# A change to a kernel

A Trainium2 kernel in raw Bass. Each change is traced through the code before it is run; then its result is given, and at the end why.

## The inputs

From the reference program:

~~~python
kernel_name = 'mk_decoder_preln_d2_seqx_r8_a91ad9'
~~~

The reference program's inputs, by name, type and shape:

~~~text
x: float32 [4, 256, 256]
itok_BxS_13_99985: int32 [4, 256]
ctx_2048: float32 [4, 256, 256]
L0_attn_Wq: float32 [256, 256]
L0_attn_bq: float32 [256]
L0_attn_Wk: float32 [64, 256]
L0_attn_bk: float32 [64]
L0_attn_Wv: float32 [64, 256]
L0_attn_bv: float32 [64]
L0_attn_Wo: float32 [256, 256]
L0_attn_bo: float32 [256]
L0_ffn_gate_w: float32 [8, 256]
L0_ffn_w1: float32 [8, 256, 352]
L0_ffn_w2: float32 [8, 176, 256]
L0_ffn_sw1: float32 [176, 256]
L0_ffn_sw2: float32 [176, 256]
L0_ffn_sw3: float32 [256, 176]
L1_attn_in_proj_w: float32 [2112, 256]
L1_attn_conv1d_weight: float32 [1536, 1, 4]
L1_attn_conv1d_bias: float32 [1536]
L1_attn_z_bias: float32 [512]
L1_attn_D: float32 [64]
L1_attn_out_proj_w: float32 [256, 512]
L1_ffn_gate_weight: float32 [8, 256]
L1_ffn_gate_up_weights: float32 [8, 352, 256]
L1_ffn_down_weights: float32 [8, 256, 176]
L1_ffn_shared_gate_up: float32 [704, 256]
L1_ffn_shared_down: float32 [256, 352]
~~~

## The kernel

This version passes the check below. Parts that the changes do not touch are left out, as marked.

~~~python
from contextlib import ExitStack
import numpy as np
import concourse.bass as bass
from concourse import mybir
ALU = mybir.AluOpType
ACT = mybir.ActivationFunctionType
AX = mybir.AxisListType
F32 = mybir.dt.float32
BF16 = mybir.dt.bfloat16
I32 = mybir.dt.int32
U32 = mybir.dt.uint32
P = 128
B, L, D = 4, 256, 256
TOK = B * L
NT = L // P
KD = D // P
EPS = 1e-5
NH, HD = 16, 16
NKV = 4
QSCALE = HD ** -0.5
NEG = -1e30
SLOTS = 6
KQ = SLOTS * HD
VW = 32
VOCAB, E0 = 12500, 4
PER_EXPERT = VOCAB // E0
NE, FE = 8, 176
HALF = TOK // 2
TH = HALF // P
ROUTED = NE * FE // P
SHARED = {"C": 2, "F": 3}
WCOLS = KD * 2 * P + D
DI, NS, NG, NV = 512, 64, 8, 64
PV = DI // NV
CONV = DI + 2 * NG * NS
CT = CONV // P
KS = 4
NB = 12
HG = 4
NHG = NV // HG
RR = 3 + 3 * HG
RA = HG // 2 * 3 * NHG
def schedule(stages):
    steps = []
    after = {s: stages[i + 1] if i + 1 < len(stages) else None for i, s in enumerate(stages)}
    def norm(s, b):
        if after[s] is not None:
            steps.append(("ln", after[s], b))
    def turn(s, b):
        if s is not None and s != "E":
            steps.append(("lt", s, b))
# ... lines 52 to 55 left out
    for s in stages:
        steps.append(("switch", s, 0))
        nxt = after[s]
# ... lines 59 to 110 left out
        elif s in "CF":
# ... lines 112 to 125 left out
        elif s == "D":
            def prep(u):
                return [("dz", s, u), ("dt", s, u), ("acum", s, u), ("at", s, u), ("xt", s, u)]
            for i in range(CT // 2):
                steps.append(("din", s, (0, i)))
            steps.extend(prep(0))
            steps.append(("cb", s, 0))
            while late:
                turn(*late.pop(0))
            for u in range(B * NT):
                b, c = divmod(u, NT)
                ahead = []
                if b + 1 < B:
                    ahead += [("din", s, (b + 1, 3 * c + i)) for i in range(3)]
                if u + 1 < B * NT:
                    ahead += prep(u + 1)
                cut = -(-len(ahead) // 4)
                for q in range(4):
                    steps.append(("ssd", s, (u, q)))
                    steps.extend(ahead[q * cut:(q + 1) * cut])
                if u + 1 < B * NT:
                    steps.append(("cb", s, u + 1))
                steps.append(("state", s, u))
                steps.append(("dy", s, u))
                if c == NT - 1:
                    norm(s, b)
                    if b:
                        turn(nxt, b - 1)
            late.append((nxt, B - 1))
    return steps
def number(steps):
    at = {r: {} for r in "TVAOGWY"}
    def fill(ring, *key):
        at[ring][key] = len(at[ring])
    for kind, s, i in steps:
        if kind in ("lt", "m_t", "gate", "cw_t", "acum", "at", "dy"):
# ... lines 162 to 191 left out
        if kind in ("b_y", "moe_y"):
# ... lines 193 to 203 left out
        if kind == "ssd":
            for k in range(4):
                fill("A", kind, s, i[0], 4 * i[1] + k)
# ... lines 207 to 216 left out
def decoder(nc, A, out, stages="ABCDEF"):
    steps = schedule(stages)
    at = number(steps)
    with ExitStack() as ctx:
        def sb(name, shape, dt=F32):
            return ctx.enter_context(nc.sbuf_tensor("s_" + name, shape, dt))
        def ps(name):
            return ctx.enter_context(nc.psum_tensor(name, [P, 512], F32))
        def sem(name):
            return ctx.enter_context(nc.semaphore(name))
        bank = [ps(f"bank{i}") for i in range(8)]
        V = bank[0:2]
        AR = [bank[2], bank[3], bank[6]]
        O = bank[4:6]
        T = bank[7]
        G = bank[0:4]
        CW = bank[4]
        Y = bank[5:7]
# ... lines 235 to 242 left out
        ident = sb("ident", [P, P])
        identb = sb("identb", [P, P], BF16)
        masks = sb("masks", [P, 2 * P], BF16)
        maskt = sb("maskt", [P, P], BF16)
        ctxn = sb("ctxn", [P, B * NT, D])
        wqkv = sb("wqkv", [P, KD, 384])
        wo = sb("wo", [P, KD, D])
# ... lines 250 to 252 left out
        ctxT = sb("ctxT", [P, E0, KD, D])
        mask = sb("mask", [P, E0, TOK], BF16)
        NW = 3
        wmoe = sb("wmoe", [P, NW, WCOLS])
# ... lines 257 to 274 left out
        ARENA = 23600
        arena = sb("arena", [P, ARENA])
        at_ = [0]
        def cut(words, dt=F32, parts=P):
            a = arena[0:parts, at_[0]:at_[0] + words]
            at_[0] += words
            assert at_[0] <= ARENA, at_
            return a if dt is F32 else a.bitcast(dt)
        QT = cut(2 * NH * L // 2, BF16).rearrange("p (c h q) -> p c h q", c=2, h=NH)
        KT = cut(2 * NH * L // 2, BF16).rearrange("p (c h q) -> p c h q", c=2, h=NH)
# ... lines 285 to 290 left out
        MT = cut(L // 2, BF16, 2 * NH)
        NPT = 4
        PT = cut(NPT * 512).rearrange("p (c n) -> p c n", c=NPT)
# ... lines 294 to 301 left out
        NA = 3
# ... lines 303 to 307 left out
        NRAW = 2
# ... lines 309 to 311 left out
        zs = cut(2 * DI).rearrange("p (c n) -> p c n", c=2)
# ... lines 313 to 316 left out
        AT = cut(2 * P // 2, BF16, RA).rearrange("p (i s) -> p i s", i=2)
        nAT = cut(2 * P // 2, BF16, RA).rearrange("p (i s) -> p i s", i=2)
        rows_s = cut(NHG * HG * P // 2, BF16, RR).rearrange("p (j g s) -> p j g s", j=HG, g=NHG)
        rows_z = cut(NHG * P // 2, BF16, RR).rearrange("p (g z) -> p g z", g=NHG)
        Xt = cut(2 * DI).rearrange("p (c n) -> p c n", c=2)
        Bt = cut(DI)
        XD = cut(DI)
        Du = cut(2 * DI).rearrange("p (c n) -> p c n", c=2)
        CBs = cut(NG * P).rearrange("p (g s) -> p g s", g=NG)
        NM = 3
        M = cut(NM * 512).rearrange("p (c n) -> p c n", c=NM)
        stt = cut(NG // 2 * NS).rearrange("p (g n) -> p g n", g=NG // 2)
        yo = cut(DI)
        yf = cut(DI)
        yfT = cut(DI).rearrange("p (k q) -> p k q", k=DI // P)
        def sems(names):
            return [sem(n) for n in names.split()]
        x_in, const_in, attn_in, ctx_in, tok_in, gate_in, mix_in, hot_in = sems(
            "x_in const_in attn_in ctx_in tok_in gate_in mix_in hot_in")
# ... lines 336 to 338 left out
        t_full, t_read, v_full, v_read, a_full, a_read, o_read = sems(
            "t_full t_read v_full v_read a_full a_read o_read")
# ... lines 341 to 351 left out
        ap_ready, decin_ready, dec_ready, rows_landed = sems("ap_ready decin_ready dec_ready rows_landed")
        du_ready, xd_ready, m_ready, m_used, yf_ready = sems("du_ready xd_ready m_ready m_used yf_ready")
# ... lines 354 to 356 left out
        def ln_index(s, b):
            return first[s] * B + b
        def attn_index(s, b):
            return attns.index(s) * B + b
        def xn_of(s, b):
            if s == "E":
                k = sum(t < s for t in turned) % 2
                return xnT[:, k].rearrange("p k t -> p (k t)").rearrange("p (n d) -> p n d", d=D)[:, NT * b:NT * b + NT, :]
            return xn[:, ln_index(s, b) % 2]
        def xnT_of(s):
            return xnT[:, turned.index(s) % 2]
        def added(s, b):
            if s in "AE":
                return attn_added, attn_index(s, b) + 1
            if s in "BCF":
                return y_read, at["Y"][s, b] + 1
            return v_read, at["V"]["dy", s, NT * b + 1] + 1
        def previous(s):
            return added(stages[first[s] - 1], B - 1)
        def on_pool(pair):
            return False
        def ssd_on_pool(hg):
            return hg % 4 == 3
# ... lines 380 to 382 left out
        def row(name, n):
            return A[name].rearrange("(a n) -> a n", a=1).to_broadcast([P, n])
        block = ctx.enter_context(nc.Block())
        m_pool = sem("m_pool")
        def g_other(s):
            return sum(k[0] == "b_h" for k in at["G"])
        def conv(eng, e, s, i, ready):
            b, j = i
            n = b * (CT // 2) + j
            r = raw[:, n % NRAW]
            eng.wait_ge(a_read, at["A"]["din", s, b, j] + 1)
            if b >= 2:
                eng.wait_ge(v_read, at["V"]["dy", s, NT * (b - 2) + 1] + 1)
# ... lines 396 to 408 left out
        def conv_index(i):
            b, j = i
            mine = [on_pool(q) == on_pool(j) for q in range(CT // 2)]
            return b * sum(mine) + sum(mine[:j])
        def decayed(eng, e, s, i, mine):
            u, q = i
            for hg in range(4 * q, 4 * q + 4):
                if ssd_on_pool(hg) != mine:
                    continue
                k = NHG * u + hg
                if hg < 4:
                    eng.wait_ge(v_read, at["V"]["cb", s, u, 1] + 1)
                eng.wait_ge(a_read, at["A"]["ssd", s, u, hg] + 1)
                m = M[:, k % NM, :].rearrange("p (h z) -> p h z", h=HG)
                e.tensor_tensor(m, m, CBs[:, hg // (NV // NG):NG:NG // HG, :],
                                ALU.mult).then_inc(m_sem(hg), 1)
        def m_sem(hg):
            return m_pool if ssd_on_pool(hg) else m_ready
        def m_value(u, hg):
            mine = [ssd_on_pool(q) == ssd_on_pool(hg) for q in range(NHG)]
            return u * sum(mine) + sum(mine[:hg + 1])
        def silu(act, a, s, m):
            b, j = divmod(m, CT // 2)
            act.wait_ge(conv_pool if on_pool(j) else conv_dve, KS * (conv_index((b, j)) + 1))
            v = xs[:, b % 2, 2 * j:2 * j + 2, :]
            a.activation(v, v, ACT.Silu).then_inc(xs_ready, 1)
        def moe_half(s, hf):
            return 2 * (s == "F" and "C" in first) + hf
        def stage_of(ring, key):
            return key[0] if ring == "Y" else key[1]
        def w_all(s):
            return 2 * (SHARED[s] + ROUTED)
        def stack_end(k, t):
            s = attns[k // B]
            return at["A"]["stack_t", s, k % B, t, 2 if s == "A" else 3]
        @block.sync
        def _(sp):
# ... lines 446 to 464 left out
            for kind, s, i in steps:
# ... lines 466 to 477 left out
                elif kind == "switch" and s == "D":
                    if first[s]:
                        sp.wait_ge(*previous(s))
                    sp.dma_start(rows_s[3:RR, :, :, :], A["onehot"]).then_inc(hot_in, 16)
                    sp.dma_start(rows_z[0:3, :, :], A["ones3"]).then_inc(hot_in, 16)
                elif kind == "moe" and i[1] < SHARED[s] + ROUTED:
                    k = at["G"]["moe", s, i[0], i[1]] - g_other(s)
                    if k >= NW:
                        sp.wait_ge(w_used, k - NW + 1)
                    sp.dma_start(wmoe[:, k % NW, :], A["w" + s][i[1]]).then_inc(w_in[k % NW], 16)
                elif kind == "at":
                    sp.wait_ge(t_read, at["T"]["at", s, i] + 1)
                    if i:
                        sp.wait_ge(a_full, at["A"]["ssd", s, i - 1, NHG - 1] + 1)
                    for j in range(HG):
                        h = 3 * NHG * (j % 2)
                        sp.dma_start(rows_s[0:3, j, :, :], AT[h:h + 3 * NHG, j // 2, :]).then_inc(rows_landed, 16)
                    for h in range(2):
                        sp.dma_start(rows_z[3 + 6 * h:9 + 6 * h, :, :], nAT[:, h, :]).then_inc(rows_landed, 16)
# ... lines 497 to 503 left out
        def _(pool):
            g = nc.gpsimd
            own = [0]
            def link(ins):
                own[0] += 1
                ins.then_inc(pl, 1)
                pool.wait_ge(pl, own[0])
            link(g.memset(mhalf[:, :], -0.5))
            for kind, s, i in steps:
# ... lines 513 to 553 left out
                elif kind == "switch" and s == "D":
                    if first[s]:
                        pool.wait_ge(*previous(s))
                    g.memset(raw[:, :, :, 0:KS - 1], 0.0).then_inc(raw_cleared, 1)
                    pool.wait_ge(raw_cleared, 1)
                elif kind == "din" and on_pool(i[1]):
                    conv(pool, g, s, i, conv_pool)
# ... lines 561 to 573 left out
                elif kind == "xt":
# ... lines 575 to 577 left out
                    if i >= 2:
                        pool.wait_ge(yf_ready, i - 1)
                    g.tensor_tensor(Du[:, c, :].rearrange("p (h w) -> p h w", w=PV),
                                    Xt[:, c, :].rearrange("p (h w) -> p h w", w=PV),
                                    dtb[:, c, 7, :].unsqueeze(2).to_broadcast([P, NV, PV]), ALU.mult).then_inc(du_ready, 1)
                    if c == 0:
                        pool.wait_ge(dec_ready, i + 1)
# ... lines 585 to 592 left out
        def _(act):
            a = nc.scalar
            own = [0]
            def link(ins):
                own[0] += 1
                ins.then_inc(ac, 1)
                act.wait_ge(ac, own[0])
            def start(s):
                if first[s]:
                    act.wait_ge(*previous(s))
            for kind, s, i in steps:
# ... lines 604 to 628 left out
                elif kind == "pv":
# ... lines 630 to 633 left out
                    if p >= NPT:
                        kk, jj = divmod(p - NPT, NB)
                        act.wait_ge(pv_used, 8 * kk + 1 + (jj if jj < 4 else 4 + (jj - 4) // 2))
                    a.activation(PT[:, p % NPT, :], AR[n % 3][:, :], ACT.Exp).then_inc(a_read, 1)
                elif kind == "y_t":
                    b, q = i
# ... lines 640 to 687 left out
                elif kind == "dz":
                    if i % NT == 0:
                        silu(act, a, s, i // NT * (CT // 2) + CT // 2 - 1)
                    act.wait_ge(t_full, at["T"]["dz", s, i] + 1)
                    if i >= 2:
                        act.wait_ge(du_ready, i - 1)
                    a.copy(dtb[:, i % 2, 0, :], T[:, 0:NV]).then_inc(t_read, 1)
                    act.wait_ge(v_read, at["V"]["dz", s, i] + 1)
                    if i >= 2:
# ... lines 697 to 718 left out
                elif kind == "xt":
                    n = at["A"]["xt", s, i, 0]
                    act.wait_ge(a_full, n + 1)
                    if i >= 2:
                        act.wait_ge(m_used, NHG * (i - 1))
                        act.wait_ge(du_ready, i - 1)
                    a.copy(Xt[:, i % 2, :], AR[n % 3][:, :]).then_inc(a_read, 1)
                    if i % 2 == 0:
                        n = at["A"]["xt", s, i, 1]
                        act.wait_ge(a_full, n + 1)
                        if i:
                            act.wait_ge(t_full, at["T"]["state", s, i - 2] + 1)
                        a.copy(Bt, AR[n % 3][:, :]).then_inc(a_read, 1)
                elif kind == "ssd":
                    u, q = i
                    for hg in range(4 * q, 4 * q + 4):
                        n = at["A"]["ssd", s, u, hg]
                        k = NHG * u + hg
                        act.wait_ge(a_full, n + 1)
                        if k >= NM:
                            act.wait_ge(m_used, k - NM + 1)
                        a.activation(M[:, k % NM, :], AR[n % 3][:, :], ACT.Exp).then_inc(a_read, 1)
                elif kind == "state" and i % 2 == 0:
                    act.wait_ge(t_full, at["T"]["state", s, i] + 1)
                    if i:
                        act.wait_ge(v_full, at["V"]["state", s, i - 1, 1] + 1)
                    a.copy(stt[:, :, :], T[:, 0:NG // 2 * NS].rearrange("p (g n) -> p g n", g=NG // 2)).then_inc(t_read, 1)
                elif kind == "dy":
                    act.wait_ge(t_full, at["T"]["dy", s, i] + 1)
                    if i:
                        act.wait_ge(v_full, at["V"]["dy", s, i - 1] + 1)
                    a.copy(yfT[:, :, :], T[:, :].rearrange("p (k q) -> p k q", k=DI // P)).then_inc(t_read, 1)
        @block.tensor
        def _(pe):
            mm = nc.tensor.matmul
            tr = nc.tensor.transpose
            def t_bank(*key):
                if at["T"][key]:
                    pe.wait_ge(t_read, at["T"][key])
                return T
            def v_bank(*key):
                n = at["V"][key]
                if n >= 2:
                    pe.wait_ge(v_read, n - 1)
                return V[n % 2]
            def a_bank(*key):
                n = at["A"][key]
                if n >= 3:
                    pe.wait_ge(a_read, n - 2)
                return AR[n % 3]
            def o_bank(*key):
                n = at["O"][key]
                if n >= 2:
                    pe.wait_ge(o_read, n - 1)
                return O[n % 2]
            def scan(s, u, hg):
                pe.wait_ge(m_sem(hg), m_value(u, hg))
                k = NHG * u + hg
                bk = O[at["O"]["ssd", s, u] % 2]
                for h in range(HG):
                    head = NHG * h + hg
                    ins = mm(bk[:, head * PV:(head + 1) * PV], M[:, k % NM, h * P:(h + 1) * P],
                             Xt[:, u % 2, head * PV:(head + 1) * PV], start=True, stop=True)
                ins.then_inc(m_used, 1)
            pe.wait_ge(const_in, 64)
            for kind, s, i in steps:
                if kind == "switch":
# ... lines 786 to 799 left out
                    if s == "D":
                        pe.wait_ge(mix_in, 96)
                        pe.wait_ge(hot_in, 32)
# ... lines 803 to 884 left out
                    def values(j):
                        q, h4 = (0, j) if j < 4 else (1, j - 4)
                        kept = [12 * ka + j] if q == 0 else [12 * ka + 4 + 2 * h4, 12 * ka + 5 + 2 * h4]
                        bk = O[at["O"]["pv", s, i, q] % 2]
                        if h4 == 0:
                            o_bank("pv", s, i, q)
                        pe.wait_ge(a_read, at["A"]["pv", s, i, j if q == 0 else 5 + 2 * h4] + 1)
                        for kt in range(q + 1):
                            for h in range(4 * h4, 4 * h4 + 4):
                                g = h // (NH // NKV) if s == "A" else h
                                c32 = slice(VW * (h % 4), VW * (h % 4) + VW)
                                ins = mm(bk[c32, h4 * P:(h4 + 1) * P], vaug[:, ka % 3, kt, g, :],
                                         PT[:, kept[kt] % NPT, (h % 4) * P:(h % 4 + 1) * P],
                                         start=(kt == 0), stop=(kt == q), skip_group_check=True)
                        ins.then_inc(pv_used, 1)
# ... lines 900 to 906 left out
                elif kind == "y_t":
# ... lines 908 to 1046 left out
                elif kind == "cb":
                    b, c = divmod(i, NT)
                    for par in range(2):
                        bk = v_bank("cb", s, i, par)
                        rows = slice(NS * par, NS * par + NS)
                        for g2_ in range(NG // 2):
                            ins = mm(bk[:, g2_ * P:(g2_ + 1) * P], xs[rows, b % 2, 4 + g2_, c * P:(c + 1) * P],
                                     xs[rows, b % 2, 8 + g2_, c * P:(c + 1) * P], start=True, stop=True)
                        ins.then_inc(v_full, 1)
                elif kind == "ssd":
                    u, q = i
                    if q == 0:
                        pe.wait_ge(rows_landed, 16 * 6 * (u + 1))
                        o_bank("ssd", s, u)
                        pe.wait_ge(a_read, at["A"]["xt", s, u, 0] + 1)
                    for hg in range(4 * q, 4 * q + 4):
                        bk = a_bank("ssd", s, u, hg)
                        mm(bk[:, :], identb[:, :], maskt[:, :].unsqueeze(1).to_broadcast([P, HG, P]),
                           start=True, stop=False, skip_group_check=True)
                        mm(bk[:, :], rows_z[:, hg, :], rows_s[:, :, hg, :], start=False, stop=True,
                           skip_group_check=True).then_inc(a_full, 1)
                        if hg:
                            scan(s, u, hg - 1)
                    if q == 3:
                        scan(s, u, NHG - 1)
# ... lines 1072 to 1080 left out
                elif kind == "state":
                    b = i // NT
                    pe.wait_ge(t_read, at["T"]["state", s, i - 1] + 1)
                    for par in range(2):
                        bk = v_bank("state", s, i, par)
                        rows = slice(NS * par, NS * par + NS)
                        for g2_ in range(NG // 2):
                            ins = mm(bk[:, g2_ * NS:(g2_ + 1) * NS], xs[rows, b % 2, 8 + g2_, P:L], stt[rows, g2_, :],
                                     start=True, stop=True)
                        ins.then_inc(v_full, 1)
                elif kind == "dy":
                    bk = t_bank("dy", s, i)
                    pe.wait_ge(yf_ready, i + 1)
                    for k in range(DI // P):
                        ins = tr(bk[:, k * P:(k + 1) * P], yf[:, k * P:(k + 1) * P], ident[:, :])
                    ins.then_inc(t_full, 1)
                    bk = v_bank("dy", s, i)
                    pe.wait_ge(t_read, at["T"]["dy", s, i] + 1)
# ... lines 1099 to 1102 left out
        def _(dve):
            v = nc.vector
            own = [0]
            def link(ins):
                own[0] += 1
                ins.then_inc(dv, 1)
                dve.wait_ge(dv, own[0])
            dve.wait_ge(x_in, 64)
            for kind, s, i in steps:
# ... lines 1112 to 1181 left out
                elif kind == "y_t":
# ... lines 1183 to 1331 left out
                elif kind == "cb":
                    if i:
                        dve.wait_ge(m_pool, m_value(i - 1, NHG - 1))
                    for par in range(2):
                        n = at["V"]["cb", s, i, par]
                        dve.wait_ge(v_full, n + 1)
                        v.tensor_copy(CBs[:, par:NG:2, :], V[n % 2][:, :].rearrange("p (g s) -> p g s", g=NG // 2)
                                      ).then_inc(v_read, 1)
                elif kind == "ssd":
                    decayed(dve, v, s, i, False)
                elif kind == "state" and i % 2 == 1:
                    dve.wait_ge(dec_ready, i + 1)
                    for par in range(2):
# ... lines 1345 to 1348 left out
                        for g_ in range(NG // 2):
                            ins = v.tensor_tensor(o4[:, g_], V[n % 2][:, g_ * NS:(g_ + 1) * NS].rearrange("p (h w) -> p h w", w=PV),
                                                  e4[:, g_].unsqueeze(2).to_broadcast([P, NG, PV]), ALU.mult)
                        ins.then_inc(v_read, 1)
                elif kind == "dy":
                    b, c = divmod(i, NT)
                    n = at["O"]["ssd", s, i]
                    dve.wait_ge(m_used, NHG * (i + 1))
                    dve.wait_ge(du_ready, i + 1)
                    dve.wait_ge(zs_ready, i + 1)
                    if i:
                        dve.wait_ge(t_full, at["T"]["dy", s, i - 1] + 1)
                    v.tensor_tensor(yf, O[n % 2][:, :], Du[:, c, :], ALU.add).then_inc(o_read, 1)
                    dve.wait_ge(o_read, n + 1)
                    if c:
                        dve.wait_ge(v_read, at["V"]["state", s, i, 1] + 1)
                        link(v.tensor_tensor(yf, yf, yo, ALU.add))
                    v.tensor_tensor(yf, yf, zs[:, c, :], ALU.mult).then_inc(yf_ready, 1)
                    n = at["V"]["dy", s, i]
                    dve.wait_ge(v_full, n + 1)
                    v.tensor_tensor(x[:, i, :], x[:, i, :], V[n % 2][:, 0:D], ALU.add).then_inc(v_read, 1)
def layouts(inp):
    bf = np.dtype("bfloat16")
    f = {k: np.asarray(v) for k, v in inp.items()}
    def rows(w):
        return np.ascontiguousarray(w.reshape(-1, P, w.shape[1]).transpose(1, 0, 2))
# ... lines 1375 to 1388 left out
    def tiles(gate, up, down, n):
        pad = n * P - gate.shape[1]
        gate, up = (np.pad(w, ((0, 0), (0, pad))).reshape(KD, P, n, P) for w in (gate, up))
        down = np.pad(down, ((0, pad), (0, 0))).reshape(n, P, D)
        gu = np.stack([gate, up], 3).transpose(2, 1, 0, 3, 4).reshape(n, P, 2 * KD * P)
        return np.concatenate([gu, down], 2)
    def cat(w):
        return w.transpose(1, 0, 2).reshape(D, NE * FE)
# ... lines 1397 to 1414 left out
    turn = np.tile(np.cos(theta) + np.sin(theta), (1, 2)).astype(np.float32)
    arrays["rope"] = np.ascontiguousarray(np.concatenate([np.tile(turn * np.float32(QSCALE), (1, NH)), np.tile(turn, (1, NKV))],
                                                         1).reshape(NT, P, -1).transpose(1, 0, 2))
    expert = (np.arange(ROUTED * P) // FE).reshape(ROUTED, P)
    arrays["sel"] = np.tile(expert[None] == np.arange(NE)[:, None, None], (3, 1, 1)).astype(bf)
    arrays["iota"] = np.tile(np.arange(NE, dtype=np.float32), (P, 1))
    arrays["tri"] = np.stack([-(i[:, None] <= i[None, :]).astype(np.float32), -np.ones((P, P), np.float32)], 1)
    arrays["onehot"] = np.tile(np.repeat(np.eye(HG), 3, 0)[:, :, None, None], (1, 1, NHG, P)).astype(bf)
    arrays["ones3"] = np.ones((3, NHG, P)).astype(bf)
    return arrays
def kernel(**inputs):
    import concourse.bacc as bacc
    from concourse.bass_utils import run_bass_kernel_spmd
    nc = bacc.Bacc("TRN2", target_bir_lowering=False, num_devices=1)
    arrays = layouts(inputs)
    args = {n: nc.dram_tensor(f"in_{n}", a.shape, mybir.dt.from_np(a.dtype), kind="ExternalInput").ap()
            for n, a in arrays.items()}
    out = nc.dram_tensor("out_x", (B, L, D), F32, kind="ExternalOutput").ap()
    decoder(nc, args, out)
    r = run_bass_kernel_spmd(nc, [{f"in_{n}": a for n, a in arrays.items()}], core_ids=[0])
    return r.results[0]["out_x"]
~~~

## The check

Each version is built for the chip and then run in the instruction-level simulator with its race detector on. The run must end, and the outputs must be finite and agree with the reference within bounds. A version can fail by a data race, a semaphore race, a deadlock, NaN or inf, wrong values, a read of memory that it has not written, or a refusal by the build. The simulator fills memory that was never written with NaN and refuses most reads of bytes that still belong to an earlier tile. The race detector takes semaphore waits and drains, with what follows from them, as order. Queue order serves between TensorE's matmuls and transposes, except in the row-tile case below; on another engine it does not order a compute instruction's write after an earlier compute instruction's read, whatever the distance. It also counts as data races, when nothing orders them, two engines on one PSUM bank and 32-partition quadrant, reads included; two matmuls from different row tiles of one tiling mode into one bank and quadrant; and two Pool instructions in which different Q7 cores both read or both write the same 16 partitions, the cores being counted from each operand's start partition. A wait on an engine's compute instruction covers its earlier compute instructions. Most reads of SBUF or PSUM bytes last written under another tensor's name are refused, padding included.

## Change 1, to the kernel above

~~~diff
--- before.py
+++ after.py
@@ -29,6 +29,7 @@
 TH = HALF // P
 ROUTED = NE * FE // P
 SHARED = {"C": 2, "F": 3}
+EARLY = KD * (384 + D) + E0 * KD * D + E0 * TOK // 2
 WCOLS = KD * 2 * P + D
 DI, NS, NG, NV = 512, 64, 8, 64
 PV = DI // NV
@@ -38,6 +39,7 @@
 NB = 12
 HG = 4
 NHG = NV // HG
+LAG = 2
 RR = 3 + 3 * HG
 RA = HG // 2 * 3 * NHG
 def schedule(stages):
@@ -124,33 +126,43 @@
                     norm(s, b)
                     late.append((nxt, b))
         elif s == "D":
-            def prep(u):
-                return [("dz", s, u), ("dt", s, u), ("acum", s, u), ("at", s, u), ("xt", s, u)]
+            steps.append(("dz", s, 0))
             for i in range(CT // 2):
                 steps.append(("din", s, (0, i)))
-            steps.extend(prep(0))
-            steps.append(("cb", s, 0))
+                if i < 3:
+                    steps.append((("dt", "acum", "at")[i], s, 0))
             while late:
                 turn(*late.pop(0))
-            for u in range(B * NT):
+            steps.append(("zs", s, 0))
+            steps.append(("xt", s, 0))
+            steps.append(("cb", s, 0))
+            units = B * NT
+            for u in range(units + 1):
                 b, c = divmod(u, NT)
-                ahead = []
-                if b + 1 < B:
-                    ahead += [("din", s, (b + 1, 3 * c + i)) for i in range(3)]
-                if u + 1 < B * NT:
-                    ahead += prep(u + 1)
-                cut = -(-len(ahead) // 4)
-                for q in range(4):
-                    steps.append(("ssd", s, (u, q)))
-                    steps.extend(ahead[q * cut:(q + 1) * cut])
-                if u + 1 < B * NT:
-                    steps.append(("cb", s, u + 1))
-                steps.append(("state", s, u))
-                steps.append(("dy", s, u))
-                if c == NT - 1:
-                    norm(s, b)
-                    if b:
-                        turn(nxt, b - 1)
+                beside = {}
+                if u:
+                    beside[LAG] = [("y_t", s, u - 1)]
+                    beside[LAG + 1] = [("dy_t", s, u - 1)]
+                    beside[LAG + 3] = [("dy", s, u - 1)]
+                if u < units:
+                    beside.setdefault(1, []).append(("state", s, u))
+                if u < units and b + 1 < B:
+                    for i in range(3):
+                        beside.setdefault(4 * i + 1, []).append(("din", s, (b + 1, 3 * c + i)))
+                if u + 1 < units:
+                    for hg, kind in ((4, "dz"), (5, "dt"), (8, "acum"), (10, "at"), (11, "zs"), (13, "xt"), (14, "cb")):
+                        beside.setdefault(hg, []).append((kind, s, u + 1))
+                for hg in range(NHG if u < units else LAG + 4):
+                    if u < units:
+                        steps.append(("ssd", s, (u, hg)))
+                    elif hg == 0:
+                        steps.append(("ssd_end", s, units))
+                    steps.extend(beside.get(hg, []))
+                if c == 0 and b:
+                    norm(s, b - 1)
+                    if b > 1:
+                        turn(nxt, b - 2)
+            turn(nxt, B - 2)
             late.append((nxt, B - 1))
     return steps
 def number(steps):
@@ -158,7 +170,7 @@
     def fill(ring, *key):
         at[ring][key] = len(at[ring])
     for kind, s, i in steps:
-        if kind in ("lt", "m_t", "gate", "cw_t", "acum", "at", "dy"):
+        if kind in ("lt", "m_t", "gate", "cw_t", "acum", "at", "dy_t"):
             fill("T", kind, s, i)
         if kind == "dz":
             fill("V", kind, s, i)
@@ -202,8 +214,7 @@
             for par in range(2):
                 fill("V", kind, s, i, par)
         if kind == "ssd":
-            for k in range(4):
-                fill("A", kind, s, i[0], 4 * i[1] + k)
+            fill("A", kind, s, *i)
             if i[1] == 0:
                 fill("O", kind, s, i[0])
         if kind == "state" and i % 2 == 0:
@@ -245,13 +256,14 @@
         masks = sb("masks", [P, 2 * P], BF16)
         maskt = sb("maskt", [P, P], BF16)
         ctxn = sb("ctxn", [P, B * NT, D])
-        wqkv = sb("wqkv", [P, KD, 384])
-        wo = sb("wo", [P, KD, D])
+        early = sb("early", [P, EARLY])
+        wqkv = early[:, 0:KD * 384].rearrange("p (k n) -> p k n", k=KD)
+        wo = early[:, KD * 384:KD * (384 + D)].rearrange("p (k n) -> p k n", k=KD)
         bqkv = sb("bqkv", [P, 384])
         bo = sb("bo", [P, D])
         rope = sb("rope", [P, NT, 320])
-        ctxT = sb("ctxT", [P, E0, KD, D])
-        mask = sb("mask", [P, E0, TOK], BF16)
+        ctxT = early[:, KD * (384 + D):KD * (384 + D) + E0 * KD * D].rearrange("p (e k d) -> p e k d", e=E0, k=KD)
+        mask = early[:, EARLY - E0 * TOK // 2:].bitcast(BF16).rearrange("p (e t) -> p e t", e=E0)
         NW = 3
         wmoe = sb("wmoe", [P, NW, WCOLS])
         gatew = sb("gatew", [P, 2, KD, NE])
@@ -272,7 +284,7 @@
         zb = sb("zb", [P, DI])
         dskip = sb("dskip", [P, NV])
         tri = sb("tri", [P, 2, P])
-        ARENA = 23600
+        ARENA = 27200
         arena = sb("arena", [P, ARENA])
         at_ = [0]
         def cut(words, dt=F32, parts=P):
@@ -316,14 +328,21 @@
         ap_ = cut(3 * NV // 2, BF16).rearrange("p (j m g) -> p j m g", j=HG, m=3)
         AT = cut(2 * P // 2, BF16, RA).rearrange("p (i s) -> p i s", i=2)
         nAT = cut(2 * P // 2, BF16, RA).rearrange("p (i s) -> p i s", i=2)
-        rows_s = cut(NHG * HG * P // 2, BF16, RR).rearrange("p (j g s) -> p j g s", j=HG, g=NHG)
-        rows_z = cut(NHG * P // 2, BF16, RR).rearrange("p (g z) -> p g z", g=NHG)
+        RS, RZ = NHG * HG * P // 2, NHG * P // 2
+        rows_s = [a.rearrange("p (j g s) -> p j g s", j=HG, g=NHG)
+                  for a in (cut(RS, BF16, RR), early[0:RR, 0:RS].bitcast(BF16))]
+        rows_z = [a.rearrange("p (g z) -> p g z", g=NHG)
+                  for a in (cut(RZ, BF16, RR), early[0:RR, RS:RS + RZ].bitcast(BF16))]
+        XS = NHG * P
+        xsp = [a.rearrange("p (g h j q w) -> p g h j q w", g=HG, h=NHG // HG, j=HG, w=PV)
+               for a in (cut(XS), wmoe[:, :, :].rearrange("p n w -> p (n w)")[:, 0:XS])]
+        ys = cut(DI)
         Xt = cut(2 * DI).rearrange("p (c n) -> p c n", c=2)
         Bt = cut(DI)
         XD = cut(DI)
         Du = cut(2 * DI).rearrange("p (c n) -> p c n", c=2)
-        CBs = cut(NG * P).rearrange("p (g s) -> p g s", g=NG)
-        NM = 3
+        CBs = cut(2 * NG * P).rearrange("p (c g s) -> p c g s", c=2, g=NG)
+        NM = 4
         M = cut(NM * 512).rearrange("p (c n) -> p c n", c=NM)
         stt = cut(NG // 2 * NS).rearrange("p (g n) -> p g n", g=NG // 2)
         yo = cut(DI)
@@ -350,6 +369,7 @@
         zs_ready, nab_ready, u_ready, w_ready, ln_ready, dt_ready = sems(
             "zs_ready nab_ready u_ready w_ready ln_ready dt_ready")
         ap_ready, decin_ready, dec_ready, rows_landed = sems("ap_ready decin_ready dec_ready rows_landed")
+        xsp_ready = sem("xsp_ready")
         du_ready, xd_ready, m_ready, m_used, yf_ready = sems("du_ready xd_ready m_ready m_used yf_ready")
         first = {s: i for i, s in enumerate(stages)}
         turned = [s for s in stages if s != "E"]
@@ -392,7 +412,7 @@
             r = raw[:, n % NRAW]
             eng.wait_ge(a_read, at["A"]["din", s, b, j] + 1)
             if b >= 2:
-                eng.wait_ge(v_read, at["V"]["dy", s, NT * (b - 2) + 1] + 1)
+                eng.wait_ge(v_read, at["V"]["state", s, NT * (b - 2) + 1, 1] + 1)
             for k in range(KS):
                 for h in range(2):
                     ct = 2 * j + h
@@ -411,17 +431,16 @@
             mine = [on_pool(q) == on_pool(j) for q in range(CT // 2)]
             return b * sum(mine) + sum(mine[:j])
         def decayed(eng, e, s, i, mine):
-            u, q = i
-            for hg in range(4 * q, 4 * q + 4):
-                if ssd_on_pool(hg) != mine:
-                    continue
-                k = NHG * u + hg
-                if hg < 4:
-                    eng.wait_ge(v_read, at["V"]["cb", s, u, 1] + 1)
-                eng.wait_ge(a_read, at["A"]["ssd", s, u, hg] + 1)
-                m = M[:, k % NM, :].rearrange("p (h z) -> p h z", h=HG)
-                e.tensor_tensor(m, m, CBs[:, hg // (NV // NG):NG:NG // HG, :],
-                                ALU.mult).then_inc(m_sem(hg), 1)
+            u, hg = i
+            if ssd_on_pool(hg) != mine:
+                return
+            k = NHG * u + hg
+            if hg < 4:
+                eng.wait_ge(v_read, at["V"]["cb", s, u, 1] + 1)
+            eng.wait_ge(a_read, at["A"]["ssd", s, u, hg] + 1)
+            m = M[:, k % NM, :].rearrange("p (h z) -> p h z", h=HG)
+            e.tensor_tensor(m, m, CBs[:, u % 2, hg // (NV // NG):NG:NG // HG, :],
+                            ALU.mult).then_inc(m_sem(hg), 1)
         def m_sem(hg):
             return m_pool if ssd_on_pool(hg) else m_ready
         def m_value(u, hg):
@@ -478,8 +497,11 @@
                 elif kind == "switch" and s == "D":
                     if first[s]:
                         sp.wait_ge(*previous(s))
-                    sp.dma_start(rows_s[3:RR, :, :, :], A["onehot"]).then_inc(hot_in, 16)
-                    sp.dma_start(rows_z[0:3, :, :], A["ones3"]).then_inc(hot_in, 16)
+                    sp.wait_ge(attn_in, 80)
+                    sp.wait_ge(ctx_in, 32)
+                    for c in range(2):
+                        sp.dma_start(rows_s[c][3:RR, :, :, :], A["onehot"]).then_inc(hot_in, 16)
+                        sp.dma_start(rows_z[c][0:3, :, :], A["ones3"]).then_inc(hot_in, 16)
                 elif kind == "moe" and i[1] < SHARED[s] + ROUTED:
                     k = at["G"]["moe", s, i[0], i[1]] - g_other(s)
                     if k >= NW:
@@ -487,13 +509,13 @@
                     sp.dma_start(wmoe[:, k % NW, :], A["w" + s][i[1]]).then_inc(w_in[k % NW], 16)
                 elif kind == "at":
                     sp.wait_ge(t_read, at["T"]["at", s, i] + 1)
-                    if i:
-                        sp.wait_ge(a_full, at["A"]["ssd", s, i - 1, NHG - 1] + 1)
+                    if i >= 2:
+                        sp.wait_ge(a_full, at["A"]["ssd", s, i - 2, NHG - 1] + 1)
                     for j in range(HG):
                         h = 3 * NHG * (j % 2)
-                        sp.dma_start(rows_s[0:3, j, :, :], AT[h:h + 3 * NHG, j // 2, :]).then_inc(rows_landed, 16)
+                        sp.dma_start(rows_s[i % 2][0:3, j, :, :], AT[h:h + 3 * NHG, j // 2, :]).then_inc(rows_landed, 16)
                     for h in range(2):
-                        sp.dma_start(rows_z[3 + 6 * h:9 + 6 * h, :, :], nAT[:, h, :]).then_inc(rows_landed, 16)
+                        sp.dma_start(rows_z[i % 2][3 + 6 * h:9 + 6 * h, :, :], nAT[:, h, :]).then_inc(rows_landed, 16)
             for landed, loads in ((x_in, 4), (const_in, 4), (attn_in, 5), (ctx_in, 2), (gate_in, 3), (mix_in, 6)):
                 sp.wait_ge(landed, 16 * loads)
             for b in range(B):
@@ -554,6 +576,8 @@
                 elif kind == "switch" and s == "D":
                     if first[s]:
                         pool.wait_ge(*previous(s))
+                    for a in xsp:
+                        g.memset(a, 0.0)
                     g.memset(raw[:, :, :, 0:KS - 1], 0.0).then_inc(raw_cleared, 1)
                     pool.wait_ge(raw_cleared, 1)
                 elif kind == "din" and on_pool(i[1]):
@@ -577,6 +601,12 @@
                     pool.wait_ge(dt_ready, i + 1)
                     if i >= 2:
                         pool.wait_ge(yf_ready, i - 1)
+                    if i >= 2:
+                        pool.wait_ge(m_used, NHG * (i - 1))
+                    x5 = Xt[:, c, :].rearrange("p (j g q w) -> p g j q w", j=HG, g=HG, w=PV)
+                    for h in range(HG):
+                        ins = g.tensor_copy(xsp[c][:, :, h, :, h, :], x5[:, :, :, h, :])
+                    ins.then_inc(xsp_ready, 1)
                     g.tensor_tensor(Du[:, c, :].rearrange("p (h w) -> p h w", w=PV),
                                     Xt[:, c, :].rearrange("p (h w) -> p h w", w=PV),
                                     dtb[:, c, 7, :].unsqueeze(2).to_broadcast([P, NV, PV]), ALU.mult).then_inc(du_ready, 1)
@@ -635,7 +665,7 @@
                         kk, jj = divmod(p - NPT, NB)
                         act.wait_ge(pv_used, 8 * kk + 1 + (jj if jj < 4 else 4 + (jj - 4) // 2))
                     a.activation(PT[:, p % NPT, :], AR[n % 3][:, :], ACT.Exp).then_inc(a_read, 1)
-                elif kind == "y_t":
+                elif kind == "y_t" and s != "D":
                     b, q = i
                     act.wait_ge(pv_used, 8 * attn_index(s, b) + 4 * (q + 1))
                     if (b, q) > (0, 0):
@@ -692,6 +722,7 @@
                     if i >= 2:
                         act.wait_ge(du_ready, i - 1)
                     a.copy(dtb[:, i % 2, 0, :], T[:, 0:NV]).then_inc(t_read, 1)
+                elif kind == "zs":
                     act.wait_ge(v_read, at["V"]["dz", s, i] + 1)
                     if i >= 2:
                         act.wait_ge(yf_ready, i - 1)
@@ -720,8 +751,9 @@
                     n = at["A"]["xt", s, i, 0]
                     act.wait_ge(a_full, n + 1)
                     if i >= 2:
-                        act.wait_ge(m_used, NHG * (i - 1))
+                        act.wait_ge(xsp_ready, i - 1)
                         act.wait_ge(du_ready, i - 1)
+                        act.wait_ge(xd_ready, (i - 2) // 2 + 1)
                     a.copy(Xt[:, i % 2, :], AR[n % 3][:, :]).then_inc(a_read, 1)
                     if i % 2 == 0:
                         n = at["A"]["xt", s, i, 1]
@@ -730,21 +762,25 @@
                             act.wait_ge(t_full, at["T"]["state", s, i - 2] + 1)
                         a.copy(Bt, AR[n % 3][:, :]).then_inc(a_read, 1)
                 elif kind == "ssd":
-                    u, q = i
-                    for hg in range(4 * q, 4 * q + 4):
-                        n = at["A"]["ssd", s, u, hg]
-                        k = NHG * u + hg
-                        act.wait_ge(a_full, n + 1)
-                        if k >= NM:
-                            act.wait_ge(m_used, k - NM + 1)
-                        a.activation(M[:, k % NM, :], AR[n % 3][:, :], ACT.Exp).then_inc(a_read, 1)
+                    u, hg = i
+                    n = at["A"]["ssd", s, u, hg]
+                    k = NHG * u + hg
+                    act.wait_ge(a_full, n + 1)
+                    if k >= NM:
+                        act.wait_ge(m_used, k - NM + 1)
+                    a.activation(M[:, k % NM, :], AR[n % 3][:, :], ACT.Exp).then_inc(a_read, 1)
                 elif kind == "state" and i % 2 == 0:
                     act.wait_ge(t_full, at["T"]["state", s, i] + 1)
                     if i:
                         act.wait_ge(v_full, at["V"]["state", s, i - 1, 1] + 1)
                     a.copy(stt[:, :, :], T[:, 0:NG // 2 * NS].rearrange("p (g n) -> p g n", g=NG // 2)).then_inc(t_read, 1)
-                elif kind == "dy":
-                    act.wait_ge(t_full, at["T"]["dy", s, i] + 1)
+                elif kind == "y_t" and s == "D":
+                    act.wait_ge(m_used, NHG * (i + 1))
+                    if i:
+                        act.wait_ge(v_full, at["V"]["y_t", s, i - 1] + 1)
+                    a.copy(ys, O[at["O"]["ssd", s, i] % 2][:, :]).then_inc(o_read, 1)
+                elif kind == "dy_t":
+                    act.wait_ge(t_full, at["T"]["dy_t", s, i] + 1)
                     if i:
                         act.wait_ge(v_full, at["V"]["dy", s, i - 1] + 1)
                     a.copy(yfT[:, :, :], T[:, :].rearrange("p (k q) -> p k q", k=DI // P)).then_inc(t_read, 1)
@@ -772,13 +808,17 @@
                     pe.wait_ge(o_read, n - 1)
                 return O[n % 2]
             def scan(s, u, hg):
+                k = NHG * u + hg
+                if hg == 0:
+                    bk = o_bank("ssd", s, u)
+                    pe.wait_ge(xsp_ready, u + 1)
                 pe.wait_ge(m_sem(hg), m_value(u, hg))
-                k = NHG * u + hg
                 bk = O[at["O"]["ssd", s, u] % 2]
-                for h in range(HG):
-                    head = NHG * h + hg
-                    ins = mm(bk[:, head * PV:(head + 1) * PV], M[:, k % NM, h * P:(h + 1) * P],
-                             Xt[:, u % 2, head * PV:(head + 1) * PV], start=True, stop=True)
+                quarter, h = divmod(hg, HG)
+                for j in range(HG):
+                    ins = mm(bk[j * 32:(j + 1) * 32, quarter * P:(quarter + 1) * P],
+                             xsp[u % 2][:, quarter, h, j, :, :].rearrange("p q w -> p (q w)"),
+                             M[:, k % NM, j * P:(j + 1) * P], start=(h == 0), stop=(h == HG - 1), skip_group_check=True)
                 ins.then_inc(m_used, 1)
             pe.wait_ge(const_in, 64)
             for kind, s, i in steps:
@@ -799,7 +839,7 @@
                         pe.wait_ge(gate_in, 48)
                     if s == "D":
                         pe.wait_ge(mix_in, 96)
-                        pe.wait_ge(hot_in, 32)
+                        pe.wait_ge(hot_in, 64)
                 elif kind == "lt":
                     n = ln_index(s, i)
                     bk = t_bank("lt", s, i)
@@ -904,6 +944,12 @@
                         values(4 + (step - 7) // 2)
                     if step == NB - 1:
                         values(7)
+                elif kind == "y_t" and s == "D":
+                    bk = v_bank("y_t", s, i)
+                    pe.wait_ge(o_read, at["O"]["ssd", s, i] + 1)
+                    for q in range(HG):
+                        ins = tr(bk[:, q * P:(q + 1) * P], ys[:, q * P:(q + 1) * P], ident[:, :])
+                    ins.then_inc(v_full, 1)
                 elif kind == "y_t":
                     b, q = i
                     bk = v_bank("y_t", s, i)
@@ -1054,21 +1100,20 @@
                                      xs[rows, b % 2, 8 + g2_, c * P:(c + 1) * P], start=True, stop=True)
                         ins.then_inc(v_full, 1)
                 elif kind == "ssd":
-                    u, q = i
-                    if q == 0:
+                    u, hg = i
+                    if hg == 0:
                         pe.wait_ge(rows_landed, 16 * 6 * (u + 1))
-                        o_bank("ssd", s, u)
-                        pe.wait_ge(a_read, at["A"]["xt", s, u, 0] + 1)
-                    for hg in range(4 * q, 4 * q + 4):
-                        bk = a_bank("ssd", s, u, hg)
-                        mm(bk[:, :], identb[:, :], maskt[:, :].unsqueeze(1).to_broadcast([P, HG, P]),
-                           start=True, stop=False, skip_group_check=True)
-                        mm(bk[:, :], rows_z[:, hg, :], rows_s[:, :, hg, :], start=False, stop=True,
-                           skip_group_check=True).then_inc(a_full, 1)
-                        if hg:
-                            scan(s, u, hg - 1)
-                    if q == 3:
-                        scan(s, u, NHG - 1)
+                    bk = a_bank("ssd", s, u, hg)
+                    mm(bk[:, :], identb[:, :], maskt[:, :].unsqueeze(1).to_broadcast([P, HG, P]),
+                       start=True, stop=False, skip_group_check=True)
+                    mm(bk[:, :], rows_z[u % 2][:, hg, :], rows_s[u % 2][:, :, hg, :], start=False, stop=True,
+                       skip_group_check=True).then_inc(a_full, 1)
+                    k = NHG * u + hg - LAG
+                    if k >= 0:
+                        scan(s, *divmod(k, NHG))
+                elif kind == "ssd_end":
+                    for k in range(NHG * i - LAG, NHG * i):
+                        scan(s, *divmod(k, NHG))
                 elif kind == "state" and i % 2 == 0:
                     bk = t_bank("state", s, i)
                     pe.wait_ge(xd_ready, i // 2 + 1)
@@ -1088,14 +1133,15 @@
                             ins = mm(bk[:, g2_ * NS:(g2_ + 1) * NS], xs[rows, b % 2, 8 + g2_, P:L], stt[rows, g2_, :],
                                      start=True, stop=True)
                         ins.then_inc(v_full, 1)
-                elif kind == "dy":
-                    bk = t_bank("dy", s, i)
+                elif kind == "dy_t":
+                    bk = t_bank("dy_t", s, i)
                     pe.wait_ge(yf_ready, i + 1)
                     for k in range(DI // P):
                         ins = tr(bk[:, k * P:(k + 1) * P], yf[:, k * P:(k + 1) * P], ident[:, :])
                     ins.then_inc(t_full, 1)
+                elif kind == "dy":
                     bk = v_bank("dy", s, i)
-                    pe.wait_ge(t_read, at["T"]["dy", s, i] + 1)
+                    pe.wait_ge(t_read, at["T"]["dy_t", s, i] + 1)
                     for k in range(DI // P):
                         ins = mm(bk[:, 0:D], yfT[:, k, :], wout[:, k, :], start=(k == 0), stop=(k == DI // P - 1))
                     ins.then_inc(v_full, 1)
@@ -1179,7 +1225,7 @@
                         dve.wait_ge(t_full, at["T"]["m_t", attns[(k - 1) // B], (k - 1) % B] + 1)
                     link(v.tensor_copy(mp[:, :, 0, :], nM))
                     v.tensor_tensor(mp[:, :, 1, :], nM, mp[:, :, 0, :], ALU.subtract).then_inc(mp_ready, 1)
-                elif kind == "y_t":
+                elif kind == "y_t" and s != "D":
                     b, q = i
                     k = attn_index(s, b)
                     n = at["V"]["y_t", s, i]
@@ -1330,12 +1376,12 @@
                     link(v.tensor_copy(ap_[:, :, 1, :], rest))
                     v.tensor_tensor(ap_[:, :, 2, :], rest, ap_[:, :, 1, :], ALU.subtract).then_inc(ap_ready, 1)
                 elif kind == "cb":
-                    if i:
-                        dve.wait_ge(m_pool, m_value(i - 1, NHG - 1))
+                    if i >= 2:
+                        dve.wait_ge(m_pool, m_value(i - 2, NHG - 1))
                     for par in range(2):
                         n = at["V"]["cb", s, i, par]
                         dve.wait_ge(v_full, n + 1)
-                        v.tensor_copy(CBs[:, par:NG:2, :], V[n % 2][:, :].rearrange("p (g s) -> p g s", g=NG // 2)
+                        v.tensor_copy(CBs[:, i % 2, par:NG:2, :], V[n % 2][:, :].rearrange("p (g s) -> p g s", g=NG // 2)
                                       ).then_inc(v_read, 1)
                 elif kind == "ssd":
                     decayed(dve, v, s, i, False)
@@ -1350,20 +1396,24 @@
                             ins = v.tensor_tensor(o4[:, g_], V[n % 2][:, g_ * NS:(g_ + 1) * NS].rearrange("p (h w) -> p h w", w=PV),
                                                   e4[:, g_].unsqueeze(2).to_broadcast([P, NG, PV]), ALU.mult)
                         ins.then_inc(v_read, 1)
-                elif kind == "dy":
+                elif kind == "y_t":
                     b, c = divmod(i, NT)
-                    n = at["O"]["ssd", s, i]
-                    dve.wait_ge(m_used, NHG * (i + 1))
+                    n = at["V"]["y_t", s, i]
+                    dve.wait_ge(v_full, n + 1)
                     dve.wait_ge(du_ready, i + 1)
                     dve.wait_ge(zs_ready, i + 1)
                     if i:
-                        dve.wait_ge(t_full, at["T"]["dy", s, i - 1] + 1)
-                    v.tensor_tensor(yf, O[n % 2][:, :], Du[:, c, :], ALU.add).then_inc(o_read, 1)
-                    dve.wait_ge(o_read, n + 1)
+                        dve.wait_ge(t_full, at["T"]["dy_t", s, i - 1] + 1)
+                    def quarters(a):
+                        return a.rearrange("p (j g f) -> p g j f", j=HG, g=HG)
+                    v.tensor_tensor(quarters(yf), V[n % 2][:, :].rearrange("p (g j f) -> p g j f", g=HG, j=HG),
+                                    quarters(Du[:, c, :]), ALU.add).then_inc(v_read, 1)
+                    dve.wait_ge(v_read, n + 1)
                     if c:
                         dve.wait_ge(v_read, at["V"]["state", s, i, 1] + 1)
                         link(v.tensor_tensor(yf, yf, yo, ALU.add))
                     v.tensor_tensor(yf, yf, zs[:, c, :], ALU.mult).then_inc(yf_ready, 1)
+                elif kind == "dy":
                     n = at["V"]["dy", s, i]
                     dve.wait_ge(v_full, n + 1)
                     v.tensor_tensor(x[:, i, :], x[:, i, :], V[n % 2][:, 0:D], ALU.add).then_inc(v_read, 1)
~~~

### Trace

1. The diff, in order.
- Constants: `EARLY` (5376 words) and `LAG = 2`.
- `schedule`, stage D: `dz` for unit 0 moves ahead of all `din`. `dt`, `acum`, `at` fall between the first three `din`. New steps are `zs`, `y_t`, `dy_t`, `ssd_end`, and `ssd` is now one step per hg.
- `number`: `dy_t` takes the T entry and `ssd` fills one A entry.
- Buffers: `wqkv`, `wo`, `ctxT`, `mask` become views of `early`. `rows_s`/`rows_z` are doubled (second copy in `early`). New `xsp` (second copy in `wmoe`) and `ys`. `CBs` is doubled, `NM = 4`, ARENA 27200.
- `conv` and `decayed`: wait and index changes.
- SP: extra waits, four `hot_in` loads, rows by `i % 2`.
- Pool: memsets and copies into `xsp`, `xsp_ready`.
- ACT: `zs` split from `dz`, new Xt waits, `ys` copy from the O bank, `dy_t`.
- PE: `scan` transposed into 32-row slices, lag of two, D's `y_t`, `dy` split.
- DVE: `y_t` and `dy` split, `cb` indexed by unit parity.

2. `EARLY` overlay. RS = 16*4*128/2 = 4096 words and RZ = 1024, together 5120, under 5376. `sp.wait_ge(*previous(s))`, `attn_in` 80 and `ctx_in` 32 precede the loads. All views share one tensor name. The lines that read these weights are left out, so whether E uses them is not judged. The `hot_in` count of 64 agrees with four DMAs of 16.

3. `xsp`. XS = 2048 words fits wmoe's 3*768 = 2304. The memsets precede the `raw` memset, whose `raw_cleared` wait covers them. Each copy has shape [128,4,4,8] on both sides: `xsp[c][:, :, h, :, h, :]` is (g, j, w) and `x5[:, :, :, h, :]` is (g, j, w). Overwrite for i >= 2 waits `m_used` at 16(i-1), all scans through unit i-2. ACT rewrites Xt after `xsp_ready` i-1, `du_ready` i-1 and `xd_ready`; for i = 2 these are 1, 1, 1 and for i = 7 they are 6, 6, 3. All refer to units through i-2. SP's loads of F into `wmoe` after D depend on left-out waits, so nothing is concluded there.

4. `scan`. For hg = 5, quarter 1, h 1: outputs at partitions j*32, columns 128 to 255, stationary 32 columns, moving 128. `start=(h == 0)` clears bits of the bank in quadrant j. The Trainium skill's PSUM page says this clears bits and not data, and earlier quarters no longer accumulate, so their sums survive. Heads: Xt column order (j, g, q, w) matches head = 16j + 4g + q, and the transpose gives (g, j, q, w), which `quarters(yf)` maps back. The values agree.

5. M ring and lag. ACT at k waits `m_used` >= k-3. Scan k-4 was issued at step k-2, earlier in the order. At u = 1, hg = 1, scan 15 runs, and `y_t` for unit 0 follows at hg = 2 with `m_used` 16. No cycle here.

6. zs reuse: does `dz` for unit u+1 (hg 4) precede a needed order with `y_t` of u-1 (hg 2)? PE's `dy_t` at hg 3 waits `yf_ready` u before the `dz` matmuls, whose completion DVE must see before reading V. That orders it.

7. `dz` for unit 0 is now the first D step after the switch. The diff does not touch the head of ACT's `dz` branch: `if i % NT == 0:` then `silu(act, a, s, i // NT * (CT // 2) + CT // 2 - 1)`. CT = 1536/128 = 12, so CT // 2 = 6 and m = 5. Inside `silu`, b = 0, j = 5. `on_pool` is False, so the wait is `conv_dve` >= KS * (conv_index((0,5)) + 1) = 4 * 6 = 24.

8. Can those 24 increments come while ACT sits in `dz` for unit 0? The sixth group belongs to step `din (0, 5)`, whose `conv` has `eng.wait_ge(a_read, at["A"]["din", s, b, j] + 1)`. The new order is: dz 0, din 0, dt 0, din 1, acum 0, din 2, at 0, din 3, 4, 5. So din 5 stands nine steps behind the ACT instruction that needs it. In the old order all six `din` preceded `prep(0)`, which made the silu at `dz` the trailing one of its batch.

9. Does another engine run ahead past ACT and finish din 5 anyway? The printed lines that read A in stage D are on ACT; the raw copy for `din` is left out. Test PE instead, without that line. ACT's `a.copy(dtb[:, i % 2, 0, :], T[:, 0:NV]).then_inc(t_read, 1)`, the T read for dz 0, follows the silu in ACT's stream. `number` gives `acum` a T entry after that of dz 0, and T is one bank. Any `t_bank("acum", s, 0)` waits `t_read` for all earlier entries, dz 0 among them. PE reaches `acum` after din 1 and must stop there. Its call is left out, but writing the only T bank with nothing ordering it behind ACT's read would race with that read.

10. Result of the cycle: ACT waits for conv of din 5. That conv needs PE's matmul for din 5. PE is stopped at `acum` 0 for ACT's `t_read`. If ACT also makes the raw copies, it closes sooner, at din 0: ACT never reaches it, `a_read` never rises, and DVE stops in the first `conv`. The circle closes either way.

11. Would later batches show the same? For b = 1, din (1, 3), (1, 4), (1, 5) come in unit 1 at hg 1, 5, 9, while `dz` for unit 2 comes at hg 4. There i % 2 = 0, m = 11, and the wait is 4 * 12 = 48 while din (1, 4) and (1, 5) are still ahead. The fault is in every batch, not only in the prologue. The new `zs` step begins after the silu lines, so it took only the second half of the branch and the silu stayed behind.

12. Remaining places. `cb` with two CBs copies waits `m_pool` for unit i-2, and `o_bank` in scan waits before hg 0. Space: the arena grows by 14400 bytes, and the total cannot be formed from the printed lines. The wide `memset(a, 0.0)` has a contiguous view; how the builder folds its dims is not shown.

13. Weighing: the data layout, rings and slot reuse hold. The silu wait at `dz` meets a cycle at the first unit of stage D on every schedule, since each engine follows its own stream in order. A build refusal over space or dims is only possible. The forecast is a deadlock in stage D.

Verdict before the run: it deadlocks (chance of passing: 4 in 100).

### Result

The version deadlocked.

~~~text
DeadlockException: Deadlock detected!
simulate(): machine quiescent with 34 timeline(s) still parked — deadlock:
  core 0 I-1110: parked on SemWait { wait: SyncWait { sync_type: semaphore, id: 152, ant_name: Some("conv_dve"), wait_mode: sem_ge_imm, wait_value: Some(24), wait_reg: None }, receive_overhead_ns: 8 }
  core 0 I-149: parked on SemWait { wait: SyncWait { sync_type: semaphore, id: 118, ant_name: Some("t_read"), wait_mode: sem_ge_imm, wait_value: Some(29), wait_reg: None }, receive_overhead_ns: 0 }
  core 0 I-3788: parked on SemWait { wait: SyncWait { sync_type: semaphore, id: 118, ant_name: Some("t_read"), wait_mode: sem_ge_imm, wait_value: Some(27), wait_reg: None }, receive_overhead_ns: 12 }
  core 0 I-401: parked on SemWait { wait: SyncWait { sync_type: semaphore, id: 118, ant_name: Some("t_read"), wait_mode: sem_ge_imm, wait_value: Some(27), wait_reg: None }, receive_overhead_ns: 35 }
[cut]
~~~

## Trying a fix

Steps 7 to 11 found this: I-1110's `conv_dve` 24 is the `silu` wait at `dz` 0; the cut message's `t_read` waits at 27 and 29 fit engines queued behind it. The `silu` must follow the batch's sixth `din` and precede `xt`; `zs` does both.

~~~diff
--- before.py
+++ after.py
@@ -717,6 +717,4 @@
                         silu(act, a, s, m - 1)
                 elif kind == "dz":
-                    if i % NT == 0:
-                        silu(act, a, s, i // NT * (CT // 2) + CT // 2 - 1)
                     act.wait_ge(t_full, at["T"]["dz", s, i] + 1)
                     if i >= 2:
@@ -724,4 +722,6 @@
                     a.copy(dtb[:, i % 2, 0, :], T[:, 0:NV]).then_inc(t_read, 1)
                 elif kind == "zs":
+                    if i % NT == 0:
+                        silu(act, a, s, i // NT * (CT // 2) + CT // 2 - 1)
                     act.wait_ge(v_read, at["V"]["dz", s, i] + 1)
                     if i >= 2:
~~~

`zs` 0 follows `din` 5, and for later batches `zs` at hg 11 follows the last `din` at hg 9, both before `xt`. Order and number of `xs_ready` increments likely stay, since the `din` branch is left out. The open risk is a fault that the deadlock hid: F's loads into `wmoe` wait only on `w_used` in the printed lines, while `xsp[1]` lies there. A pass is somewhat likelier than not. Chance of passing: 62 in 100.

The patched version passed the check.

The run confirms that moving the two lines lets the simulation end and agree; it was not run on a chip. The patch cures the fault and gives up no part of the change. Putting the `silu` off to `zs` places it later in ACT's stream, still before `xt`. The forecast's doubt over F's loads into `wmoe` brought no race, though what orders them stays unprinted. The `xs_ready` remark rested on left-out lines, as said.

## Why change 1 failed

Each engine waits in its own program order, so a wait may rest only on work that the engines can reach without the instructions behind that wait. Before the change all six `din` of a batch preceded `prep`, which protected the `silu` at the head of `dz`. A chip would hang too, since the cycle is made of semaphore waits; not run there.

The trace in hindsight. Steps 7 and 8 decided it, and step 11 rightly carried it to later batches. Step 1 sets `at` between the first three `din`, but it follows the third, as step 8 lists it. Step 9 rested on left-out lines and said so; the `t_read` waits fit its account without naming the engines. Step 10's alternative that ACT makes the raw copies stays open. The patched version keeps the overlays and passed, which settles steps 12 and 13 on space and the memset's dims for this build.

To carry over. When a schedule step is moved ahead of others, read every engine's branch for that step and check that each wait in it can be met by work that does not need the instructions behind that wait; a trailing piece of an older batch may be riding in it.
